# A change to a kernel

A Trainium2 kernel in raw Bass. Each change is traced through the code before it is run; then its result is given, and at the end why.

## The inputs

From the reference program:

~~~python
kernel_name = 'mk_gnn_resnorm_d2_gnn_r32_2594b8'
~~~

The reference program's inputs, by name, type and shape:

~~~text
x: float32 [3125, 16]
src: int32 [103125]
dst: int32 [103125]
edge_attr_13: float32 [103125, 13]
L0_gnn_W1: float32 [16, 16]
L0_gnn_b1: float32 [16]
L0_gnn_W2: float32 [16, 16]
L0_gnn_b2: float32 [16]
L1_gnn_fnet_w1: float32 [13, 32]
L1_gnn_fnet_b1: float32 [32]
L1_gnn_fnet_w2: float32 [32, 256]
L1_gnn_fnet_b2: float32 [256]
L1_gnn_gru_w_ih: float32 [48, 16]
L1_gnn_gru_w_hh: float32 [48, 16]
L1_gnn_gru_b_ih: float32 [48]
L1_gnn_gru_b_hh: float32 [48]
~~~

## The kernel

This version passes the check below. Parts that the changes do not touch are left out, as marked.

~~~python
import concourse.bass as bass
from concourse import mybir
from contextlib import ExitStack
NODES, FEAT, EDGES, EDGE_FEAT, HIDDEN = 3125, 16, 103125, 13, 32
P = 125
NT = NODES // P
# ... lines 7 to 26 stand in the diff
    with ctx:
        def sb(name, shape, dt=f32):
            return ctx.enter_context(nc.sbuf_tensor(name, shape, dt))
# ... lines 30 to 38 stand in the diff
        first_f = sb("first_f", [CH + 1, CHUNKS])
        ident = sb("ident", [P, P])
# ... lines 41 to 75 stand in the diff
        inv_deg = sb("inv_deg", [P, NT, 1])
# ... lines 77 to 79 left out
        flag_f = sb("flag_f", [1, 1])
# ... lines 81 to 93 stand in the diff
        dst_ready = sem("dst_ready")
        bases_ready = sem("bases_ready")
        flags_sum = sem("flags_sum")
        flag_ready = sem("flag_ready")
        v_step = sem("v_step")
        onehot_ready = sem("onehot_ready")
# ... lines 100 to 109 stand in the diff
        placed = sem("placed")
        added = sem("added")
        mlp_done = sem("mlp_done")
        hidden_ready = sem("hidden_ready")
# ... lines 114 to 116 left out
        g_hidden_copied = sem("g_hidden_copied")
        g_transposed = sem("g_transposed")
        g_hidden_ready = sem("g_hidden_ready")
        g_weights = sem("g_weights")
        g_prod_ready = sem("g_prod_ready")
        g_msg_ready = sem("g_msg_ready")
# ... lines 123 to 125 left out
        table_ready = sem("table_ready")
# ... lines 127 to 136 left out
        sqrt_in = sem("sqrt_in")
# ... lines 138 to 167 stand in the diff
                      (bih[:, :], bih_in.to_broadcast([P, GATES])), (bhh[:, :], bhh_in.to_broadcast([P, GATES]))]
# ... lines 169 to 183 stand in the diff
            sp.wait_ge(out_stored, 16)
        @block.gpsimd
        def _(pool):
            pool.wait_ge(flag_ready, 1)
            general = pool.value_load(flag_i[0:1, 0:1], min_val=0, max_val=1)
# ... lines 189 to 204 stand in the diff
                        pool.wait_ge(g_idx_ready, t + (1 + (ph - 1) * TILES))
                        pool.sem_inc(gather_turn, 1)
                        pool.indirect_dma_start(
                            out=g_x[:, :], out_offset=None, in_=tables[ph],
                            in_offset=bass.IndirectOffsetOnAxis(ap=g_idx[:, 0:1], axis=0)
                        ).then_inc(g_gathered[ph], 16)
                pool.nop()
# ... lines 212 to 235 stand in the diff
                if ph == GRU1:
                    act.wait_ge(hidden_ready, CHUNKS)
                if ph > DEG:
                    act.wait_ge(table_turned, ph)
                    for b in range(7):
                        w = min(4, NT - 4 * b) * P
# ... lines 242 to 254 stand in the diff
                with act.Else():
                    if ph == GCN1:
                        steps(act, relu_hidden)
# ... lines 258 to 264 stand in the diff
                    nc.scalar.activation(gate_i[:, :, 0:32], gate_i[:, :, 0:32], ACT.Sigmoid).then_inc(rz_out, 1)
# ... lines 266 to 271 left out
        def _(dve):
            chained = [0]
            def link(ins):
                chained[0] += 1
                ins.then_inc(v_step, 1)
                dve.wait_ge(v_step, chained[0])
# ... lines 278 to 289 stand in the diff
            from_chunk = hidden[:, TILES:2 * TILES]
            for n0, n1, b in ((0, half, 0), (half, TILES, 1)):
# ... lines 292 to 294 left out
                last = nc.vector.tensor_tensor(from_chunk[:, n0:n1].rearrange("p (c j) -> p c j", j=CH),
# ... lines 296 to 311 left out
            link(nc.vector.tensor_scalar(flag_f[:, :], bank[3][0:1, 0:1], 0.5, None, ALU.is_ge))
# ... lines 313 to 339 stand in the diff
                link(nc.vector.tensor_reduce(stat[:, :, :], y[:, :, :], AX.X, ALU.add))
# ... lines 341 to 344 left out
                nc.vector.tensor_scalar(var[:, :, :], var[:, :, :], 1.0 / FEAT, 1e-5, ALU.mult, ALU.add).then_inc(sqrt_in, 1)
                dve.wait_ge(sqrt_out, turn)
                link(nc.vector.reciprocal(var[:, :, :], var[:, :, :]))
                return nc.vector.tensor_tensor(to, y[:, :, :], var[:, :, :].to_broadcast([P, NT, FEAT]), ALU.mult)
# ... lines 349 to 376 stand in the diff
                        dve.wait_ge(mlp_done, CHUNKS)
                    with dve.Fori(0, TILES) as t:
                        if ph > DEG:
                            dve.wait_ge(g_blocks, t + (1 + ph * TILES))
# ... lines 381 to 387 stand in the diff
                                                           dst_f[:, ds(t, 1)], ALU.add, ALU.is_equal)
                        last.then_inc(g_wide_ready, 1)
                        if ph > DEG:
# ... lines 391 to 401 stand in the diff
                            part = acc[:, b * BLK:(b + 1) * BLK]
                            last = nc.vector.tensor_tensor(part, part, bank[b][0:FEAT, 0:BLK], ALU.add)
                        last.then_inc(g_added, 1)
                    dve.wait_ge(g_added, 1 + (ph + 1) * TILES)
                dve.nop().then_inc(node_free, 1)
                dve.wait_ge(node_sums, ph + 1)
                if ph == DEG:
                    count = bank[7][0:P, 0:NT * FEAT].rearrange("p (t f) -> p t f", f=FEAT)[:, :, 0:1]
                    nc.vector.tensor_scalar(stat[:, :, :], count, 1.0, None, ALU.max)
                    nc.vector.tensor_scalar(var[:, :, :], count, 1.0, None, ALU.add).then_inc(sqrt_in, 1)
                    dve.wait_ge(sqrt_out, 1)
                    link(nc.vector.reciprocal(dinv[:, :, :], var[:, :, :]))
                    link(nc.vector.reciprocal(inv_deg[:, :, :], stat[:, :, :]))
# ... lines 415 to 423 stand in the diff
                    dve.wait_ge(table_turned, ph)
                    if ph == GCN1:
                        link(nc.vector.tensor_scalar(y[:, :, :], y[:, :, :], 0.0, None, ALU.max))
                        nc.vector.tensor_tensor(table[:, :, :], y[:, :, :], dinv[:, :, :].to_broadcast([P, NT, FEAT]),
                                                ALU.mult).then_inc(table_ready, 1)
                    else:
# ... lines 430 to 435 stand in the diff
                    def bias(ap, w):
                        return ap.rearrange("p (o g) -> p o g", o=1).to_broadcast([P, NT, w])
                    for b in range(3):
# ... lines 439 to 442 left out
                        last = nc.vector.tensor_tensor(gate_h[:, t0:t1, :], bank[3 + b][0:P, 0:w].rearrange("p (t g) -> p t g", g=GATES),
# ... lines 444 to 446 left out
                    nc.vector.tensor_tensor(gate_i[:, :, 0:32], gate_i[:, :, 0:32], gate_h[:, :, 0:32], ALU.add).then_inc(rz_in, 1)
                    dve.wait_ge(rz_out, ph - GRU1 + 1)
                    link(nc.vector.tensor_tensor(gate_n[:, :, 0:16], gate_i[:, :, 0:16], gate_h[:, :, 32:48], ALU.mult))
                    nc.vector.tensor_tensor(gate_n[:, :, 0:16], gate_n[:, :, 0:16], gate_i[:, :, 32:48], ALU.add).then_inc(n_in, 1)
# ... lines 451 to 454 left out
                    if ph == GRU1:
# ... lines 456 to 461 stand in the diff
                        nc.vector.tensor_copy(y[:, :, :], z[:, :, :]).then_inc(out_ready, 1)
        @block.tensor
        def _(pe):
            mm = nc.tensor.matmul
            pe.wait_ge(dst_ready, 1)
            pe.wait_ge(consts_in, 16 * (N_CONSTS + 1))
# ... lines 468 to 470 left out
            mm(bank[2][0:SLOTS, 0:CHUNKS], slot_matrix[:, :], first_f[:, :], start=True, stop=True).then_inc(bases_ready, 1)
            pe.wait_ge(flags_sum, 1)
            mm(bank[3][0:1, 0:1], stat[:, 0, :], ones[:, 0:1], start=True, stop=True).then_inc(flags_sum, 1)
# ... lines 474 to 495 stand in the diff
                for j in range(CH):
                    if ph >= GRU1:
                        win = xwin[s][:, j * 128:(j + 1) * 128].rearrange("p (n i) -> p n i", i=FEAT)
                        for q in range(4):
# ... lines 500 to 511 stand in the diff
                    part = sums_sb[s][:, :].rearrange("p (m r) -> p r m", r=4)
                    for r in range(4):
                        mm(to, part[:, r, :], w2q[:, r, :], start=(r == 0), stop=False)
                    mm(to, xsum_sb[s][:, :], b2m[:, :], start=False, stop=True).then_inc(slotted, 1)
                else:
                    mm(to, xsum_sb[s][:, :], ident[0:FEAT, 0:FEAT], start=True, stop=True).then_inc(slotted, 1)
# ... lines 518 to 534 stand in the diff
                    for t in range(NT):
                        last = mm(bank[t // 4][0:FEAT, (t % 4) * P:(t % 4 + 1) * P], table[:, t, :], ident[:, :],
                                  start=True, stop=True)
# ... lines 538 to 571 stand in the diff
                        what = ones[:, 0:FEAT] if ph == DEG else g_x[:, :] if ph <= GCN2 else g_msg[:, :]
                        pe.wait_ge(g_wide_ready, t + (1 + ph * TILES))
                        pe.wait_ge(g_added, t + (1 + ph * TILES))
                        for b in range(BLOCKS):
                            last = mm(bank[b][0:FEAT, 0:BLK], what, wide[:, b * BLK:(b + 1) * BLK], start=True, stop=True)
                        last.then_inc(g_blocks, 1)
                pe.nop()
                pe.wait_ge(node_free, ph + 1)
                if ph == DEG:
                    for t in range(NT):
                        last = mm(bank[7][0:P, t * FEAT:(t + 1) * FEAT], acc_view(t), ident[0:FEAT, 0:FEAT], start=True, stop=True)
# ... lines 583 to 597 stand in the diff
    import concourse.bacc as bacc
    from concourse.bass_utils import run_bass_kernel_spmd
    def flat(name, shape):
        return np.ascontiguousarray(np.asarray(inputs[name]).reshape(shape))
    def turned(name, shape):
        return np.ascontiguousarray(np.asarray(inputs[name]).reshape(shape).T)
    slot_matrix = np.concatenate([np.kron(np.eye(CH), np.ones((1, WIN))), np.tile(np.arange(WIN), (1, CH))])
# ... lines 605 to 611 stand in the diff
        "gw1": flat("L0_gnn_W1", (FEAT, FEAT)), "gb1": flat("L0_gnn_b1", (1, FEAT)),
# ... lines 613 to 617 left out
        "iota": np.tile(np.arange(BLK, dtype=np.float32), (P, 1)),
# ... lines 619 to 627 left out
~~~

## The check

Each version is built for the chip and then run in the instruction-level simulator with its race detector on. The run must end, and the outputs must be finite and agree with the reference within bounds. A version can fail by a data race, a semaphore race, a deadlock, NaN or inf, wrong values, a read of memory that it has not written, or a refusal by the build. The simulator fills memory that was never written with NaN and refuses most reads of bytes that still belong to an earlier tile.

## Change 1, to the kernel above

~~~diff
--- before.py
+++ after.py
@@ -7,20 +7,25 @@
 TILES = EDGES // P
 CH = 11
 CHUNKS = TILES // CH
+POOL_T = 5
+PE_T = CH - POOL_T
+KEYS = 5
+EC = PE_T * P
 WIN = 8
 SLOTS = CH * WIN
 SPAN = 64
 BLK = 456
 BLOCKS = 7
 ACCW = BLK * BLOCKS
+BASE, TURN = 32, 64
 GATES = 3 * FEAT
 CW = CH * HIDDEN
 XW = CH * WIN * FEAT
-PAIRS = 34
+QUADS = 17
 DEG, GCN1, GCN2, GRU1, GRU2 = range(5)
-def gnn_kernel(nc, x_in, src_in, dst_in, first_in, edge_t, w1_in, b1_in, gw1_in, gb1_in, gw2_in, gb2_in,
+def gnn_kernel(nc, x_in, src_in, src_flat, keys_in, dst_in, first_in, edge_t, w1_in, b1_in, gw1_in, gb1_in, gw2_in, gb2_in,
                w2_in, b2_in, wih_t, whh_t, bih_in, bhh_in, ident_in, iota_in, slot_in, out):
-    f32, i32 = mybir.dt.float32, mybir.dt.int32
+    f32, i32, bf16, f16 = mybir.dt.float32, mybir.dt.int32, mybir.dt.bfloat16, mybir.dt.float16
     ALU, ACT, AX = mybir.AluOpType, mybir.ActivationFunctionType, mybir.AxisListType
     ds = bass.ds
     ctx = ExitStack()
@@ -30,9 +35,8 @@
         def sem(name):
             return ctx.enter_context(nc.semaphore(name))
         src_i = sb("src_i", [P, TILES], i32)
-        dst_i = sb("dst_i", [P, TILES], i32)
         dst_f = sb("dst_f", [P, TILES])
-        onehot = sb("onehot", [P, TILES, WIN])
+        onehot = sb("onehot", [P, TILES, WIN], bf16)
         hidden = sb("hidden", [P, TILES * HIDDEN])
         slot_node = sb("slot_node", [SLOTS, CHUNKS])
         first_i = sb("first_i", [CH, CHUNKS], i32)
@@ -41,35 +45,49 @@
         iota = sb("iota", [P, BLK])
         slot_matrix = sb("slot_matrix", [CH + 1, SLOTS])
         ones = sb("ones", [P, P])
+        ones_half = sb("ones_half", [P, FEAT], bf16)
         w1b1 = sb("w1b1", [EDGE_FEAT + 1, HIDDEN])
         w2q = sb("w2q", [128, 4, FEAT])
         b2m = sb("b2m", [FEAT, FEAT])
         w2row = sb("w2row", [HIDDEN, FEAT * FEAT])
-        b2row = sb("b2row", [1, FEAT * FEAT])
         gw = [sb("gw1", [FEAT, FEAT]), sb("gw2", [FEAT, FEAT])]
         gb = [sb("gb1", [P, FEAT]), sb("gb2", [P, FEAT])]
         wih = sb("wih", [FEAT, GATES])
-        whh = sb("whh", [FEAT, GATES])
+        whh = sb("whh", [TURN + FEAT, GATES])[TURN:TURN + FEAT, :]
+        gw_self = [sb(f"gw_self{k}", [TURN + FEAT, FEAT])[TURN:TURN + FEAT, :] for k in range(2)]
         bih = sb("bih", [P, GATES])
         bhh = sb("bhh", [P, GATES])
-        idx = [sb(f"idx{s}", [P, CH], i32) for s in range(2)]
-        xsrc = [sb(f"xsrc{s}", [P, CH, FEAT]) for s in range(2)]
+        keys = sb("keys", [P, KEYS])
+        low_hot = sb("low_hot", [P, TILES, KEYS], bf16)
+        idx = [sb(f"idx{s}", [P, POOL_T], i32) for s in range(4)]
+        xsrc = [sb(f"xsrc{s}", [P, CH, FEAT]) for s in range(4)]
+        key_row = [sb(f"key_row{s}", [P, EC], f16) for s in range(4)]
+        key_hot = [sb(f"key_hot{s}", [P, KEYS, EC], bf16) for s in range(2)]
+        window = [sb(f"window{s}", [P, SLOTS]) for s in range(2)]
         hidden_ring = [sb(f"hidden_ring{s}", [P, CW]) for s in range(2)]
         sums_sb = [sb(f"sums_sb{s}", [128, CW]) for s in range(2)]
         xsum_sb = [sb(f"xsum_sb{s}", [FEAT, SLOTS]) for s in range(2)]
         slots_sb = [sb(f"slots_sb{s}", [SLOTS, FEAT]) for s in range(2)]
         place = [sb(f"place{s}", [SLOTS, SPAN]) for s in range(2)]
+        dst_i = hidden[:, 6 * TILES:7 * TILES].bitcast(i32)
+        low_f, key_f, key_p = (hidden[:, k * TILES:(k + 1) * TILES] for k in (2, 3, 4))
+        key_f16 = hidden[:, 5 * TILES:6 * TILES].bitcast(f16)[:, 0:TILES]
         scratch = sb("scratch", [P, 3 * NT * GATES])
         edges_sb = [scratch[0:EDGE_FEAT + 1, s * CH * P:(s + 1) * CH * P] for s in range(2)]
         xwin = [scratch[:, s * XW:(s + 1) * XW] for s in range(2)]
         wide = scratch[:, 0:ACCW]
         gate_i, gate_h, gate_n = (scratch[:, k * NT * GATES:(k + 1) * NT * GATES]
                                   .rearrange("p (t g) -> p t g", g=GATES) for k in range(3))
-        acc = sb("acc", [FEAT, ACCW])
-        table_t = sb("table_t", [FEAT, NODES])
+        rows = sb("rows", [TURN + FEAT, ACCW])
+        acc = rows[0:FEAT, :]
+        table_t = rows[TURN:TURN + FEAT, 0:NODES]
+        first_dst = rows[BASE:BASE + 1, 0:TILES].bitcast(i32)
+        b2row = rows[BASE:BASE + 1, TILES:TILES + FEAT * FEAT]
         x0 = sb("x0", [P, NT, FEAT])
         x1 = sb("x1", [P, NT, FEAT])
         table = sb("table", [P, NT, FEAT])
+        parts = sb("parts", [P, 3, NT, FEAT], bf16)
+        picked = sb("picked", [P, PE_T, KEYS, FEAT])
         y = sb("y", [P, NT, FEAT])
         z = sb("z", [P, NT, FEAT])
         dinv = sb("dinv", [P, NT, 1])
@@ -81,13 +99,15 @@
         flag_i = sb("flag_i", [1, 1], i32)
         g_idx = sb("g_idx", [P, 1], i32)
         g_x = sb("g_x", [P, FEAT])
-        g_hidden = sb("g_hidden", [P, HIDDEN])
-        g_hidden_t = sb("g_hidden_t", [HIDDEN, P])
-        g_prod = sb("g_prod", [P, FEAT, FEAT])
+        g_hidden = hidden_ring[1][:, 0:HIDDEN]
+        g_hidden_t = hidden_ring[0][0:HIDDEN, 0:P]
+        g_prod = picked[:, :, :, :].rearrange("p j b f -> p (j b) f")[:, 0:FEAT, :]
         g_msg = sb("g_msg", [P, FEAT])
         bank = [ctx.enter_context(nc.psum_tensor(f"bank{i}", [128, 512], f32)) for i in range(8)]
-        sum_bank, slot_bank, place_bank, mlp_bank = bank[0:2], bank[2:4], bank[4:6], bank[6:8]
+        sum_bank, slot_bank, place_bank, pick_bank, mlp_bank = bank[0:2], bank[2:4], bank[4:6], bank[6], bank[7]
         tables = [None] + [nc.dram_tensor(f"table_dram{k}", [NODES, FEAT], f32).ap() for k in range(1, 5)]
+        keys_dram = nc.dram_tensor("keys_dram", [P, TILES], f16).ap()
+        keys_flat = keys_dram.rearrange("(o p) t -> o (p t)", o=1)
         ints_in = sem("ints_in")
         consts_in = sem("consts_in")
         edges_in = [sem(f"edges_in{s}") for s in range(2)]
@@ -100,10 +120,20 @@
         acc_zero = sem("acc_zero")
         idx_ready = sem("idx_ready")
         gather_turn = sem("gather_turn")
-        gathered = [None] + [[sem(f"gathered{k}_{s}") for s in range(2)] for k in range(1, 5)]
+        load_turn = sem("load_turn")
+        gathered = [None] + [[sem(f"gathered{k}_{s}") for s in range(4)] for k in range(1, 5)]
+        keys_made = sem("keys_made")
+        keys_stored = sem("keys_stored")
+        key_row_in = [sem(f"key_row_in{s}") for s in range(4)]
+        key_hot_ready = sem("key_hot_ready")
+        parts_ready = sem("parts_ready")
+        pick_done = sem("pick_done")
+        picked_low = sem("picked_low")
+        xsrc_ready = sem("xsrc_ready")
         xwin_ready = sem("xwin_ready")
         place_ready = sem("place_ready")
         summed = sem("summed")
+        window_copied = sem("window_copied")
         xsum_copied = sem("xsum_copied")
         slotted = sem("slotted")
         slots_copied = sem("slots_copied")
@@ -138,30 +168,38 @@
         sqrt_out = sem("sqrt_out")
         out_ready = sem("out_ready")
         out_stored = sem("out_stored")
-        N_CONSTS = 20
+        N_CONSTS = 23
+        SLOT_USES = [len(range(r, CHUNKS, 4)) for r in range(4)]
         ROOTS = (DEG, GCN2, GRU2)
         def steps(eng, step):
-            for c in range(5):
-                step(c, c % 2)
-            with eng.Fori(0, PAIRS) as i:
-                step(i * 2 + 5, 1)
-                step(i * 2 + 6, 0)
-            for c in (73, 74):
-                step(c, c % 2)
+            for c in range(4):
+                step(c, c % 2, c % 4, c // 4 + 1)
+            with eng.Fori(0, QUADS) as i:
+                for k in range(4, 8):
+                    step(i * 4 + k, k % 2, k % 4, i + (k // 4 + 1))
+            for c in (72, 73, 74):
+                step(c, c % 2, c % 4, c // 4 + 1)
+        def later(c, n):
+            return not isinstance(c, int) or c >= n
+        def within(c, ahead):
+            return not isinstance(c, int) or c + ahead < CHUNKS
         def acc_view(t):
             return acc[:, 0:NODES].rearrange("f (p t) -> f t p", t=NT)[:, t, :]
         block = ctx.enter_context(nc.Block())
         @block.sync
         def _(sp):
-            sp.dma_start(dst_i[:, :], dst_in).then_inc(ints_in, 16)
+            sp.dma_start(dst_i, dst_in).then_inc(ints_in, 16)
             sp.dma_start(first_i[:, :], first_in).then_inc(ints_in, 16)
+            sp.dma_start(first_dst, dst_in[0:1, :]).then_inc(ints_in, 16)
             sp.dma_start(src_i[:, :], src_in).then_inc(ints_in, 16)
-            loads = [(ident[:, :], ident_in), (iota[:, :], iota_in), (slot_matrix[:, :], slot_in),
+            sp.dma_start(low_f.bitcast(i32), src_flat).then_inc(ints_in, 16)
+            loads = [(ident[:, :], ident_in), (iota[:, :], iota_in), (keys[:, :], keys_in), (slot_matrix[:, :], slot_in),
                      (x0[:, :, :], x_in.rearrange("(p t) f -> p t f", t=NT)),
                      (w1b1[0:EDGE_FEAT, :], w1_in), (w1b1[EDGE_FEAT:EDGE_FEAT + 1, :], b1_in),
-                     (b2m[:, :], b2_in.rearrange("a (i o) -> (a i) o", o=FEAT)), (b2row[:, :], b2_in),
+                     (b2m[:, :], b2_in.rearrange("a (i o) -> (a i) o", o=FEAT)), (b2row, b2_in),
                      (w2row[:, :], w2_in), (gw[0][:, :], gw1_in), (gw[1][:, :], gw2_in),
-                     (wih[:, :], wih_t), (whh[:, :], whh_t)]
+                     (wih[:, :], wih_t), (whh, whh_t),
+                     (gw_self[0], gw1_in), (gw_self[1], gw2_in)]
             loads += [(w2q[q * HIDDEN:(q + 1) * HIDDEN, :, :],
                        w2_in[:, q * 64:(q + 1) * 64].rearrange("k (i o) -> k i o", o=FEAT)) for q in range(4)]
             loads += [(gb[0][:, :], gb1_in.to_broadcast([P, FEAT])), (gb[1][:, :], gb2_in.to_broadcast([P, FEAT])),
@@ -169,15 +207,38 @@
             assert len(loads) == N_CONSTS + 1
             for to, what in loads:
                 sp.dma_start(to, what).then_inc(consts_in, 16)
+            sp.wait_ge(keys_made, 1)
+            sp.dma_start(keys_dram, key_f16).then_inc(keys_stored, 16)
+            sp.wait_ge(keys_stored, 16)
+            def load_keys(ph, c, r):
+                if later(c, 4):
+                    sp.wait_ge(key_hot_ready, c + ((ph - GCN1) * CHUNKS - 3))
+                    sp.sem_inc(load_turn, 1)
+                sp.dma_start(key_row[r][:, :], keys_flat[:, ds(c * (CH * P) + POOL_T * P, EC)].to_broadcast([P, EC])
+                             ).then_inc(key_row_in[r], 16)
             def load_edges(c, s):
-                if not isinstance(c, int) or c >= 2:
+                if later(c, 2):
                     sp.wait_ge(mlp_done, c - 1)
+                    sp.sem_inc(load_turn, 1)
                 sp.dma_start(edges_sb[s][0:EDGE_FEAT, :], edge_t[:, ds(c * (CH * P), CH * P)]).then_inc(edges_in[s], 16)
+            sp.wait_ge(flag_ready, 1)
+            general = sp.value_load(flag_i[0:1, 0:1], min_val=0, max_val=1)
             for k in range(1, 5):
                 sp.wait_ge(table_ready, k)
                 sp.dma_start(tables[k].rearrange("(p t) f -> p t f", t=NT), table[:, :, :]).then_inc(table_stored, 16)
-                if k == GCN1:
-                    steps(sp, load_edges)
+                def step(c, s, r, n):
+                    if within(c, 2):
+                        load_keys(k, c + 2, (r + 2) % 4)
+                    if k == GCN1:
+                        load_edges(c, s)
+                with sp.If(general < 1):
+                    load_keys(k, 0, 0)
+                    load_keys(k, 1, 1)
+                    steps(sp, step)
+                with sp.Else():
+                    if k == GCN1:
+                        steps(sp, lambda c, s, r, n: load_edges(c, s))
+                sp.nop()
             sp.wait_ge(table_stored, 64)
             sp.wait_ge(out_ready, 1)
             sp.dma_start(out.rearrange("(p t) f -> p t f", t=NT), y[:, :, :]).then_inc(out_stored, 16)
@@ -189,16 +250,16 @@
             for ph in range(GCN1, GRU2 + 1):
                 pool.wait_ge(table_stored, 16 * ph)
                 with pool.If(general < 1):
-                    def gather(c, s):
+                    def gather(c, s, r, n):
                         pool.wait_ge(idx_ready, c + (1 + (ph - 1) * CHUNKS))
-                        if not isinstance(c, int) or c >= 2:
-                            pool.wait_ge(summed, c + (ph * CHUNKS - 1))
+                        if later(c, 4):
+                            pool.wait_ge(summed, c + (ph * CHUNKS - 3))
                         pool.sem_inc(gather_turn, 1)
-                        for j in range(CH):
+                        for j in range(POOL_T):
                             pool.indirect_dma_start(
-                                out=xsrc[s][:, j, :], out_offset=None, in_=tables[ph],
-                                in_offset=bass.IndirectOffsetOnAxis(ap=idx[s][:, j:j + 1], axis=0)
-                            ).then_inc(gathered[ph][s], 16)
+                                out=xsrc[r][:, j, :], out_offset=None, in_=tables[ph],
+                                in_offset=bass.IndirectOffsetOnAxis(ap=idx[r][:, j:j + 1], axis=0)
+                            ).then_inc(gathered[ph][r], 16)
                     steps(pool, gather)
                 with pool.Else():
                     with pool.Fori(0, TILES) as t:
@@ -212,24 +273,30 @@
         @block.scalar
         def _(act):
             act.wait_ge(flag_ready, 1)
+            act.wait_ge(onehot_ready, 1)
             general = act.value_load(flag_i[0:1, 0:1], min_val=0, max_val=1)
-            def relu_hidden(c, s):
+            def relu_hidden(c, s, r, n):
                 act.wait_ge(mlp_done, c + 1)
-                nc.scalar.activation(hidden[:, ds(c * CW, CW)], mlp_bank[s][0:P, 0:CW], ACT.Relu).then_inc(hidden_ready, 1)
+                nc.scalar.activation(hidden[:, ds(c * CW, CW)], mlp_bank[0:P, 0:CW], ACT.Relu).then_inc(hidden_ready, 1)
             def copy_hidden(ph, c, s):
-                if not isinstance(c, int) or c >= 2:
+                if later(c, 2):
                     act.wait_ge(summed, c + (ph * CHUNKS - 1))
                 nc.scalar.activation(hidden_ring[s][:, :], hidden[:, ds(c * CW, CW)], ACT.Copy).then_inc(hidden_copied, 1)
+            def copy_window(ph, c, s):
+                if later(c, 2):
+                    act.wait_ge(summed, c + (ph * CHUNKS - 1))
+                nc.scalar.activation(window[s][:, :].rearrange("p (j n) -> p j n", n=WIN), onehot[:, ds(c * CH, CH), :], ACT.Copy
+                                     ).then_inc(window_copied, 1)
             def copy_sums(ph, c, s):
                 act.wait_ge(summed, c + (1 + ph * CHUNKS))
-                if not isinstance(c, int) or c >= 2:
+                if later(c, 2):
                     act.wait_ge(slotted, c + (ph * CHUNKS - 1))
                 if ph >= GRU1:
                     nc.scalar.activation(sums_sb[s][:, :], sum_bank[s][:, 0:CW], ACT.Copy)
                 nc.scalar.activation(xsum_sb[s][:, :], sum_bank[s][0:FEAT, CW:CW + SLOTS], ACT.Copy).then_inc(xsum_copied, 1)
             def copy_slots(ph, c, s):
                 act.wait_ge(slotted, c + (1 + ph * CHUNKS))
-                if not isinstance(c, int) or c >= 2:
+                if later(c, 2):
                     act.wait_ge(placed, c + (ph * CHUNKS - 1))
                 nc.scalar.activation(slots_sb[s][:, :], slot_bank[s][0:SLOTS, 0:FEAT], ACT.Copy).then_inc(slots_copied, 1)
             for ph in range(DEG, GRU2 + 1):
@@ -242,13 +309,15 @@
                         last = nc.scalar.activation(table_t[:, 4 * b * P:4 * b * P + w], bank[b][0:FEAT, 0:w], ACT.Copy)
                     last.then_inc(table_t_ready, 1)
                 with act.If(general < 1):
-                    def step(c, s):
+                    def step(c, s, r, n):
                         if ph == GCN1:
-                            relu_hidden(c, s)
+                            relu_hidden(c, s, r, n)
+                        if ph > DEG:
+                            copy_window(ph, c, s)
                         if ph >= GRU1:
                             copy_hidden(ph, c, s)
                         copy_sums(ph, c, s)
-                        if not isinstance(c, int) or c >= 1:
+                        if later(c, 1):
                             copy_slots(ph, c - 1, 1 - s)
                     steps(act, step)
                     copy_slots(ph, CHUNKS - 1, 0)
@@ -258,7 +327,7 @@
                     if ph >= GRU1:
                         with act.Fori(0, TILES) as t:
                             act.wait_ge(g_transposed, t + (2 + (ph - GRU1) * TILES))
-                            nc.scalar.activation(g_hidden_t[:, :], bank[7][0:HIDDEN, 256:256 + P], ACT.Copy).then_inc(g_hidden_ready, 1)
+                            nc.scalar.activation(g_hidden_t, bank[7][0:HIDDEN, 256:256 + P], ACT.Copy).then_inc(g_hidden_ready, 1)
                 act.nop()
                 if ph >= GRU1:
                     act.wait_ge(rz_in, ph - GRU1 + 1)
@@ -278,12 +347,24 @@
             for free in (g_blocks, g_added, g_transposed, g_prod_ready):
                 dve.sem_inc(free, 1)
             nc.vector.memset(ones[:, :], 1.0)
+            nc.vector.memset(ones_half[:, :], 1.0)
             link(nc.vector.memset(first_f[:, :], 1.0))
-            dve.wait_ge(ints_in, 48)
+            dve.wait_ge(ints_in, 80)
             nc.vector.tensor_copy(first_f[0:CH, :], first_i[:, :])
-            nc.vector.tensor_copy(dst_f[:, :], dst_i[:, :]).then_inc(dst_ready, 1)
+            nc.vector.tensor_copy(dst_f[:, :], dst_i).then_inc(dst_ready, 1)
             dve.wait_ge(dst_ready, 1)
             dve.wait_ge(consts_in, 16 * (N_CONSTS + 1))
+            for src, twice in ((low_f.bitcast(i32), key_f), (src_i[:, :], key_p)):
+                link(nc.vector.tensor_copy(twice, src))
+                link(nc.vector.tensor_scalar(twice, twice, -2.0, 1.0 / KEYS, ALU.add, ALU.mult))
+                link(nc.vector.tensor_scalar(twice, twice, 12582912.0, None, ALU.add))
+                link(nc.vector.tensor_scalar(twice, twice, -12582912.0, None, ALU.add))
+            nc.vector.tensor_copy(key_f16, key_f).then_inc(keys_made, 1)
+            link(nc.vector.tensor_copy(low_f, src_i[:, :]))
+            link(nc.vector.scalar_tensor_tensor(low_f, key_p, -float(KEYS), low_f, ALU.mult, ALU.add))
+            link(nc.vector.tensor_tensor(low_hot[:, :, :], low_f.rearrange("p (t o) -> p t o", o=1).to_broadcast([P, TILES, KEYS]),
+                                         iota[:, 0:KEYS].rearrange("p (o w) -> p o w", o=1).to_broadcast([P, TILES, KEYS]),
+                                         ALU.is_equal))
             dve.wait_ge(bases_ready, 1)
             half = 35 * CH
             rel = hidden[:, 0:TILES]
@@ -313,27 +394,59 @@
             link(nc.vector.tensor_copy(flag_i[:, :], flag_f[:, :]))
             dve.nop().then_inc(flag_ready, 1)
             general = dve.value_load(flag_i[0:1, 0:1], min_val=0, max_val=1)
-            def add_placed(ph, c, s):
-                first = dve.value_load(dst_i[0:1, ds(c * CH, 1) if not isinstance(c, int) else slice(c * CH, c * CH + 1)],
-                                       min_val=0, max_val=NODES - 1)
+            def window_first(c):
+                return dve.value_load(first_dst[0:1, ds(c * CH, 1)], min_val=0, max_val=NODES - 1)
+            def add_placed(ph, c, s, first):
                 dve.wait_ge(placed, c + (1 + ph * CHUNKS))
-                if not isinstance(c, int) or c >= 1:
+                if later(c, 1):
                     dve.wait_ge(added, c + ph * CHUNKS)
-                window = acc[:, ds(first, SPAN)]
-                nc.vector.tensor_tensor(window, window, place_bank[s][0:FEAT, 0:SPAN], ALU.add).then_inc(added, 1)
+                nodes = acc[:, ds(first, SPAN)]
+                nc.vector.tensor_tensor(nodes, nodes, place_bank[s][0:FEAT, 0:SPAN], ALU.add).then_inc(added, 1)
+            def take_idx(ph, c, r, n):
+                if later(c, 4):
+                    dve.wait_ge(gathered[ph][r], (n - 1) * (16 * POOL_T))
+                nc.vector.tensor_copy(idx[r][:, :], src_i[:, ds(c * CH, POOL_T)]).then_inc(idx_ready, 1)
+            def make_key_hot(ph, c, s, r, n):
+                dve.wait_ge(key_row_in[r], (n + (ph - GCN1) * SLOT_USES[r]) * 16)
+                if later(c, 2):
+                    dve.wait_ge(pick_done, c + ((ph - GCN1) * CHUNKS - 1))
+                for a in range(KEYS):
+                    last = nc.vector.tensor_scalar(key_hot[s][:, a, :], key_row[r][:, :], keys[:, a:a + 1], None, ALU.is_equal)
+                last.then_inc(key_hot_ready, 1)
+            def pick_low(ph, c, r):
+                dve.wait_ge(pick_done, c + (1 + (ph - GCN1) * CHUNKS))
+                if later(c, 4):
+                    dve.wait_ge(summed, c + (ph * CHUNKS - 3))
+                if later(c, 1):
+                    dve.wait_ge(xsrc_ready, c + (ph - GCN1) * CHUNKS)
+                nc.vector.tensor_tensor(
+                    picked[:, :, :, :].rearrange("p j b f -> p (j b) f"),
+                    pick_bank[0:P, 0:PE_T * KEYS * FEAT].rearrange("p (m f) -> p m f", f=FEAT),
+                    low_hot[:, ds(c * CH + POOL_T, PE_T), :].rearrange("p j (b o) -> p (j b) o", o=1)
+                    .to_broadcast([P, PE_T * KEYS, FEAT]), ALU.mult).then_inc(picked_low, 1)
+                dve.wait_ge(picked_low, c + (1 + (ph - GCN1) * CHUNKS))
+                nc.vector.tensor_reduce(xsrc[r][:, POOL_T:CH, :], picked[:, :, :, :].rearrange("p j b f -> p j f b"),
+                                        AX.X, ALU.add).then_inc(xsrc_ready, 1)
+            def split_table():
+                link(nc.vector.tensor_copy(parts[:, 0, :, :], table[:, :, :]))
+                link(nc.vector.tensor_tensor(z[:, :, :], table[:, :, :], parts[:, 0, :, :], ALU.subtract))
+                link(nc.vector.tensor_copy(parts[:, 1, :, :], z[:, :, :]))
+                link(nc.vector.tensor_tensor(z[:, :, :], z[:, :, :], parts[:, 1, :, :], ALU.subtract))
+                nc.vector.tensor_copy(parts[:, 2, :, :], z[:, :, :]).then_inc(parts_ready, 1)
             def make_place(ph, c, s):
-                if not isinstance(c, int) or c >= 2:
+                if later(c, 2):
                     dve.wait_ge(placed, c + (ph * CHUNKS - 1))
                 nc.vector.tensor_scalar(place[s][:, :], iota[0:SLOTS, 0:SPAN], slot_node[:, ds(c, 1)], None,
                                         ALU.is_equal).then_inc(place_ready, 1)
-            def widen(ph, c, s, users):
-                dve.wait_ge(gathered[ph][s], users * (16 * CH))
+            def widen(ph, c, s, r, n):
+                dve.wait_ge(gathered[ph][r], n * (16 * POOL_T))
                 if ph >= GRU1:
-                    if not isinstance(c, int) or c >= 2:
+                    dve.wait_ge(xsrc_ready, c + (1 + (ph - GCN1) * CHUNKS))
+                    if later(c, 2):
                         dve.wait_ge(summed, c + (ph * CHUNKS - 1))
                     nc.vector.tensor_tensor(
                         xwin[s].rearrange("p (j n i) -> p j n i", n=WIN, i=FEAT),
-                        xsrc[s][:, :, :].rearrange("p j (o i) -> p j o i", o=1).to_broadcast([P, CH, WIN, FEAT]),
+                        xsrc[r][:, :, :].rearrange("p j (o i) -> p j o i", o=1).to_broadcast([P, CH, WIN, FEAT]),
                         onehot[:, ds(c * CH, CH), :].rearrange("p j (n o) -> p j n o", o=1).to_broadcast([P, CH, WIN, FEAT]),
                         ALU.mult).then_inc(xwin_ready, 1)
             def normalise(to, turn):
@@ -349,28 +462,29 @@
             for ph in range(DEG, GRU2 + 1):
                 link(nc.vector.memset(acc[:, :], 0.0))
                 with dve.If(general < 1):
-                    def step(c, s, users):
+                    def step(c, s, r, n):
+                        if ph > DEG and within(c, 2):
+                            make_key_hot(ph, c + 2, s, (r + 2) % 4, n + (r + 2) // 4)
+                        if later(c, 2):
+                            first = window_first(c - 2)
                         if ph > DEG:
-                            if c is not None and not (isinstance(c, int) and c == CHUNKS - 1):
-                                other = users - 1 if s == 0 else users
-                                if not isinstance(c, int) or c >= 1:
-                                    dve.wait_ge(gathered[ph][1 - s], other * (16 * CH))
-                                nc.vector.tensor_copy(idx[1 - s][:, :], src_i[:, ds(c * CH + CH, CH)]).then_inc(idx_ready, 1)
-                            widen(ph, c, s, users)
+                            if within(c, 3):
+                                take_idx(ph, c + 3, (r + 3) % 4, n + (r + 3) // 4)
+                            widen(ph, c, s, r, n)
                         make_place(ph, c, s)
-                        if not isinstance(c, int) or c >= 2:
-                            add_placed(ph, c - 2, s)
+                        if later(c, 2):
+                            add_placed(ph, c - 2, s, first)
+                        if ph > DEG and within(c, 1):
+                            pick_low(ph, c + 1, (r + 1) % 4)
                     if ph > DEG:
-                        nc.vector.tensor_copy(idx[0][:, :], src_i[:, 0:CH]).then_inc(idx_ready, 1)
-                    for c in range(5):
-                        step(c, c % 2, c // 2 + 1)
-                    with dve.Fori(0, PAIRS) as i:
-                        step(i * 2 + 5, 1, i + 3)
-                        step(i * 2 + 6, 0, i + 4)
+                        for c in range(3):
+                            take_idx(ph, c, c, 1)
+                        make_key_hot(ph, 0, 0, 0, 1)
+                        make_key_hot(ph, 1, 1, 1, 1)
+                        pick_low(ph, 0, 0)
+                    steps(dve, step)
                     for c in (73, 74):
-                        step(c, c % 2, c // 2 + 1)
-                    add_placed(ph, 73, 1)
-                    add_placed(ph, 74, 0)
+                        add_placed(ph, c, c % 2, window_first(c))
                     dve.wait_ge(added, (ph + 1) * CHUNKS)
                 with dve.Else():
                     if ph == GCN1:
@@ -381,7 +495,7 @@
                             nc.vector.tensor_copy(g_idx[:, :], src_i[:, ds(t, 1)]).then_inc(g_idx_ready, 1)
                         if ph >= GRU1:
                             dve.wait_ge(g_transposed, t + (1 + (ph - GRU1) * TILES))
-                            nc.vector.tensor_copy(g_hidden[:, :], hidden[:, ds(t * HIDDEN, HIDDEN)]).then_inc(g_hidden_copied, 1)
+                            nc.vector.tensor_copy(g_hidden, hidden[:, ds(t * HIDDEN, HIDDEN)]).then_inc(g_hidden_copied, 1)
                         dve.wait_ge(g_blocks, t + (1 + ph * TILES))
                         for b in range(BLOCKS):
                             last = nc.vector.tensor_scalar(wide[:, b * BLK:(b + 1) * BLK], iota[:, :], float(b * BLK),
@@ -391,11 +505,11 @@
                             dve.wait_ge(g_gathered[ph], t * 16 + 16)
                         if ph >= GRU1:
                             dve.wait_ge(g_weights, t + (1 + (ph - GRU1) * TILES))
-                            nc.vector.tensor_tensor(g_prod[:, :, :], bank[7][0:P, 0:FEAT * FEAT].rearrange("p (i o) -> p i o", o=FEAT),
+                            nc.vector.tensor_tensor(g_prod, bank[7][0:P, 0:FEAT * FEAT].rearrange("p (i o) -> p i o", o=FEAT),
                                                     g_x[:, :].rearrange("p (i o) -> p i o", o=1).to_broadcast([P, FEAT, FEAT]),
                                                     ALU.mult).then_inc(g_prod_ready, 1)
                             dve.wait_ge(g_prod_ready, t + (2 + (ph - GRU1) * TILES))
-                            nc.vector.tensor_reduce(g_msg[:, :], g_prod[:, :, :].rearrange("p i o -> p o i"), AX.X, ALU.add).then_inc(g_msg_ready, 1)
+                            nc.vector.tensor_reduce(g_msg[:, :], g_prod.rearrange("p i o -> p o i"), AX.X, ALU.add).then_inc(g_msg_ready, 1)
                         dve.wait_ge(g_blocks, t + (2 + ph * TILES))
                         dve.wait_ge(g_added, t + (1 + ph * TILES))
                         for b in range(BLOCKS):
@@ -415,9 +529,13 @@
                     link(nc.vector.memset(scratch[0:EDGE_FEAT + 1, 0:2 * CH * P], 1.0))
                     nc.vector.tensor_tensor(table[:, :, :], x0[:, :, :], dinv[:, :, :].to_broadcast([P, NT, FEAT]),
                                             ALU.mult).then_inc(table_ready, 1)
+                    dve.wait_ge(table_ready, 1)
+                    split_table()
                 elif ph <= GCN2:
-                    conv = bank[7][0:P, 0:NT * FEAT].rearrange("p (t f) -> p t f", f=FEAT)
-                    link(nc.vector.tensor_tensor(y[:, :, :], conv, dinv[:, :, :].to_broadcast([P, NT, FEAT]), ALU.mult))
+                    edges_part, self_part = (bank[b][0:P, 0:NT * FEAT].rearrange("p (t f) -> p t f", f=FEAT) for b in (7, 6))
+                    link(nc.vector.tensor_copy(y[:, :, :], edges_part))
+                    link(nc.vector.tensor_tensor(y[:, :, :], y[:, :, :], self_part, ALU.add))
+                    link(nc.vector.tensor_tensor(y[:, :, :], y[:, :, :], dinv[:, :, :].to_broadcast([P, NT, FEAT]), ALU.mult))
                     link(nc.vector.tensor_tensor(y[:, :, :], y[:, :, :], gb[ph - GCN1][:, :].rearrange("p (o f) -> p o f", o=1)
                                                  .to_broadcast([P, NT, FEAT]), ALU.add))
                     dve.wait_ge(table_stored, 16 * ph)
@@ -430,6 +548,8 @@
                         link(nc.vector.tensor_tensor(y[:, :, :], y[:, :, :], x0[:, :, :], ALU.add))
                         link(normalise(x1[:, :, :], 2))
                         nc.vector.tensor_copy(table[:, :, :], x1[:, :, :]).then_inc(table_ready, 1)
+                    dve.wait_ge(table_ready, ph + 1)
+                    split_table()
                 else:
                     def wide3(ap, w):
                         return ap.to_broadcast([P, NT, w])
@@ -456,6 +576,8 @@
                         dve.wait_ge(table_stored, 16 * ph)
                         dve.wait_ge(table_turned, ph)
                         nc.vector.tensor_copy(table[:, :, :], y[:, :, :]).then_inc(table_ready, 1)
+                        dve.wait_ge(table_ready, ph + 1)
+                        split_table()
                     else:
                         link(nc.vector.tensor_tensor(y[:, :, :], y[:, :, :], x1[:, :, :], ALU.add))
                         link(normalise(z[:, :, :], 3))
@@ -474,22 +596,35 @@
             pe.wait_ge(flag_ready, 1)
             general = pe.value_load(flag_i[0:1, 0:1], min_val=0, max_val=1)
             pe.wait_ge(onehot_ready, 1)
-            def edge_mlp(c, s, users):
-                pe.wait_ge(edges_in[s], users * 16)
-                if not isinstance(c, int) or c >= 2:
-                    pe.wait_ge(hidden_ready, c - 1)
+            def edge_mlp(c, s, r, n):
+                pe.wait_ge(edges_in[s], (n * 2 - 1 + r // 2) * 16)
+                if later(c, 1):
+                    pe.wait_ge(hidden_ready, c)
                 for j in range(CH):
-                    last = mm(mlp_bank[s][0:P, j * HIDDEN:(j + 1) * HIDDEN], edges_sb[s][:, j * P:(j + 1) * P],
+                    last = mm(mlp_bank[0:P, j * HIDDEN:(j + 1) * HIDDEN], edges_sb[s][:, j * P:(j + 1) * P],
                               w1b1[:, :], start=True, stop=True)
                 last.then_inc(mlp_done, 1)
-            def window_sums(ph, c, s, users):
-                if not isinstance(c, int) or c >= 2:
+            def pick(ph, c, s):
+                pe.wait_ge(key_hot_ready, c + (1 + (ph - GCN1) * CHUNKS))
+                if later(c, 1):
+                    pe.wait_ge(picked_low, c + (ph - GCN1) * CHUNKS)
+                for j in range(PE_T):
+                    to = pick_bank[0:P, j * KEYS * FEAT:(j + 1) * KEYS * FEAT]
+                    for a in range(KEYS):
+                        for k in range(3):
+                            last = mm(to, key_hot[s][:, a, j * P:(j + 1) * P], parts[:, k, a * KEYS:(a + 1) * KEYS, :],
+                                      start=(a == 0 and k == 0), stop=(a == KEYS - 1 and k == 2))
+                last.then_inc(pick_done, 1)
+            def window_sums(ph, c, s, r, n):
+                if later(c, 2):
                     pe.wait_ge(xsum_copied, c + (ph * CHUNKS - 1))
                 if ph == DEG:
-                    mm(sum_bank[s][0:FEAT, CW:CW + SLOTS], ones[:, 0:FEAT], onehot[:, ds(c * CH, CH), :],
+                    mm(sum_bank[s][0:FEAT, CW:CW + SLOTS], ones_half[:, :], onehot[:, ds(c * CH, CH), :],
                        start=True, stop=True).then_inc(summed, 1)
                     return
-                pe.wait_ge(gathered[ph][s], users * (16 * CH))
+                pe.wait_ge(gathered[ph][r], n * (16 * POOL_T))
+                pe.wait_ge(window_copied, c + (1 + (ph - GCN1) * CHUNKS))
+                pe.wait_ge(xsrc_ready, c + (1 + (ph - GCN1) * CHUNKS))
                 if ph >= GRU1:
                     pe.wait_ge(xwin_ready, c + (1 + (ph - GRU1) * CHUNKS))
                     pe.wait_ge(hidden_copied, c + (1 + (ph - GRU1) * CHUNKS))
@@ -500,12 +635,12 @@
                             mm(sum_bank[s][q * 32:(q + 1) * 32, j * 32:(j + 1) * 32],
                                hidden_ring[s][:, j * HIDDEN:(j + 1) * HIDDEN], win[:, :, q * 4:(q + 1) * 4],
                                start=True, stop=True, tile_position=(0, 32 * q))
-                    last = mm(sum_bank[s][0:FEAT, CW + j * WIN:CW + (j + 1) * WIN], xsrc[s][:, j, :],
-                              onehot[:, ds(c * CH + j, 1), :], start=True, stop=True)
+                    last = mm(sum_bank[s][0:FEAT, CW + j * WIN:CW + (j + 1) * WIN], xsrc[r][:, j, :],
+                              window[s][:, j * WIN:(j + 1) * WIN], start=True, stop=True)
                 last.then_inc(summed, 1)
             def slot_sums(ph, c, s):
                 pe.wait_ge(xsum_copied, c + (1 + ph * CHUNKS))
-                if not isinstance(c, int) or c >= 2:
+                if later(c, 2):
                     pe.wait_ge(slots_copied, c + (ph * CHUNKS - 1))
                 to = slot_bank[s][0:SLOTS, 0:FEAT]
                 if ph >= GRU1:
@@ -518,17 +653,9 @@
             def place_slots(ph, c, s):
                 pe.wait_ge(slots_copied, c + (1 + ph * CHUNKS))
                 pe.wait_ge(place_ready, c + (1 + ph * CHUNKS))
-                if not isinstance(c, int) or c >= 2:
+                if later(c, 2):
                     pe.wait_ge(added, c + (ph * CHUNKS - 1))
                 mm(place_bank[s][0:FEAT, 0:SPAN], slots_sb[s][:, :], place[s][:, :], start=True, stop=True).then_inc(placed, 1)
-            def pe_steps(step):
-                for c in range(5):
-                    step(c, c % 2, c // 2 + 1)
-                with pe.Fori(0, PAIRS) as i:
-                    step(i * 2 + 5, 1, i + 3)
-                    step(i * 2 + 6, 0, i + 4)
-                for c in (73, 74):
-                    step(c, c % 2, c // 2 + 1)
             for ph in range(DEG, GRU2 + 1):
                 if ph > DEG:
                     pe.wait_ge(table_ready, ph)
@@ -538,34 +665,39 @@
                     last.then_inc(table_turned, 1)
                     pe.wait_ge(table_t_ready, ph)
                 with pe.If(general < 1):
-                    def step(c, s, users):
+                    def step(c, s, r, n):
+                        if ph > DEG and within(c, 1):
+                            pick(ph, c + 1, 1 - s)
                         if ph == GCN1:
-                            edge_mlp(c, s, users)
-                        window_sums(ph, c, s, users)
-                        if not isinstance(c, int) or c >= 1:
+                            edge_mlp(c, s, r, n)
+                        window_sums(ph, c, s, r, n)
+                        if later(c, 1):
                             slot_sums(ph, c - 1, 1 - s)
-                        if not isinstance(c, int) or c >= 2:
+                        if later(c, 2):
                             place_slots(ph, c - 2, s)
                     if ph == GRU1:
                         pe.wait_ge(hidden_ready, CHUNKS)
-                    pe_steps(step)
+                    if ph > DEG:
+                        pe.wait_ge(parts_ready, ph)
+                        pick(ph, 0, 0)
+                    steps(pe, step)
                     slot_sums(ph, 74, 0)
                     place_slots(ph, 73, 1)
                     place_slots(ph, 74, 0)
                 with pe.Else():
                     if ph == GCN1:
-                        pe_steps(edge_mlp)
+                        steps(pe, edge_mlp)
                         pe.wait_ge(hidden_ready, CHUNKS)
                     with pe.Fori(0, TILES) as t:
                         if ph >= GRU1:
                             pe.wait_ge(g_prod_ready, t + (1 + (ph - GRU1) * TILES))
                             pe.wait_ge(g_hidden_copied, t + (1 + (ph - GRU1) * TILES))
-                            mm(bank[7][0:HIDDEN, 256:256 + P], g_hidden[:, :], ident[:, :],
+                            mm(bank[7][0:HIDDEN, 256:256 + P], g_hidden, ident[:, :],
                                start=True, stop=True).then_inc(g_transposed, 1)
                             pe.wait_ge(g_hidden_ready, t + (1 + (ph - GRU1) * TILES))
                             weights = bank[7][0:P, 0:FEAT * FEAT]
-                            mm(weights, g_hidden_t[:, :], w2row[:, :], start=True, stop=False)
-                            mm(weights, ones[0:1, :], b2row[:, :], start=False, stop=True).then_inc(g_weights, 1)
+                            mm(weights, g_hidden_t, w2row[:, :], start=True, stop=False)
+                            mm(weights, ones[BASE:BASE + 1, :], b2row, start=False, stop=True).then_inc(g_weights, 1)
                             pe.wait_ge(g_msg_ready, t + (1 + (ph - GRU1) * TILES))
                         if ph > DEG:
                             pe.wait_ge(g_gathered[ph], t * 16 + 16)
@@ -583,15 +715,15 @@
                     last.then_inc(node_sums, 1)
                 elif ph <= GCN2:
                     for t in range(NT):
-                        to = bank[7][0:P, t * FEAT:(t + 1) * FEAT]
-                        mm(to, acc_view(t), gw[ph - GCN1][:, :], start=True, stop=False)
-                        last = mm(to, table_t[:, t * P:(t + 1) * P], gw[ph - GCN1][:, :], start=False, stop=True)
+                        at = slice(t * FEAT, (t + 1) * FEAT)
+                        mm(bank[7][0:P, at], acc_view(t), gw[ph - GCN1][:, :], start=True, stop=True)
+                        last = mm(bank[6][0:P, at], table_t[:, t * P:(t + 1) * P], gw_self[ph - GCN1], start=True, stop=True)
                     last.then_inc(node_sums, 1)
                 else:
                     for t in range(NT):
                         at = slice((t % 10) * GATES, (t % 10 + 1) * GATES)
                         mm(bank[t // 10][0:P, at], acc_view(t), wih[:, :], start=True, stop=True)
-                        last = mm(bank[3 + t // 10][0:P, at], table_t[:, t * P:(t + 1) * P], whh[:, :], start=True, stop=True)
+                        last = mm(bank[3 + t // 10][0:P, at], table_t[:, t * P:(t + 1) * P], whh, start=True, stop=True)
                     last.then_inc(node_sums, 1)
 def kernel(**inputs):
     import numpy as np
@@ -605,7 +737,8 @@
     slot_matrix[0] -= 1
     arrays = {
         "x": flat("x", (NODES, FEAT)),
-        "src": turned("src", (TILES, P)), "dst": turned("dst", (TILES, P)),
+        "src": turned("src", (TILES, P)), "src_flat": flat("src", (P, TILES)),
+        "keys": np.arange(P * KEYS, dtype=np.float32).reshape(P, KEYS), "dst": turned("dst", (TILES, P)),
         "first": np.ascontiguousarray(np.asarray(inputs["dst"])[::P].reshape(CHUNKS, CH).T),
         "edge_t": turned("edge_attr_13", (EDGES, EDGE_FEAT)),
         "w1": flat("L1_gnn_fnet_w1", (EDGE_FEAT, HIDDEN)), "b1": flat("L1_gnn_fnet_b1", (1, HIDDEN)),
~~~

### Trace

1. The hunks in order.
 - Constants: POOL_T=5, PE_T=6, KEYS=5, EC=750, QUADS=17.
 - SBUF: onehot becomes bf16. New: ones_half, gw_self×2, keys, low_hot, key_row×4, key_hot×2, window×2, parts, picked. `rows` holds acc (partitions 0–15), b2row and first_dst (partition 32) and table_t (64–79). dst_i, low_f, key_f, key_p and key_f16 alias `hidden`; g_hidden, g_hidden_t and g_prod alias other tiles.
 - PSUM: pick_bank = bank 6, mlp_bank = bank 7 alone.
 - Semaphores: load_turn, gathered×4, key_row_in×4, keys_made, keys_stored, key_hot_ready, pick_done, picked_low, xsrc_ready, window_copied, parts_ready.
 - `steps` becomes four-fold. SP loads key rows; pool gathers 5 tiles; act copies windows; dve builds key_hot and picks; pe picks by matmul. The self part of GCN goes to bank 6.

2. Loop shape: c=0..3, then Fori 17 with k=4..7 gives 4..71, then 72,73,74. In the body k%2 and k%4 match c, and n = i+k//4+1 = i+2 for k=4..7, while c=4i+k gives c//4+1 = i+2. TILES=825, CHUNKS=75, EC=6·125=750. SLOT_USES = 19,19,19,18. All agree.

3. Constants count. Before `loads +=`: ident, iota, keys, slot_matrix, x0, two w1b1, b2m, b2row, w2row, gw×2, wih, whh, gw_self×2 = 16. Then 4 w2q = 20, and gb×2, bih, bhh = 24 = N_CONSTS+1. The assert holds. ints_in has five DMAs, 80, and dve waits for 80.

4. SBUF bytes per partition, large ones: hidden 825·32·4 = 105600; onehot 825·8·2 = 13200; src_i and dst_f 6600; low_hot 8250; scratch 3·25·48·4 = 14400; rows 3192·4 = 12768; key_row 4·1500 = 6000; key_hot 2·7500 = 15000; xsrc 4·704 = 2816; window 704; hidden_ring 2816; sums_sb 2816; picked 6·5·16·4 = 1920; parts 2400; x0,x1,table,y,z 8000; iota 1824; w2row 1024; ident, ones 1000; slot_node 300, first_i and first_f 600; place 512; xsum 704; w2q 256; gw, gb, wih, whh, gw_self, bih, bhh about 1200; others about 1400. The sum is about 212000 against roughly 212992 for 208 KiB. This is within 5 KiB, so bytes are needed.

5. Exact sum. src_i 3300, dst_f 3300 (6600), onehot 13200 (19800), hidden 105600 (125400), slot_node 300, first_i 300, first_f 300 (126300), ident 500, iota 1824, slot_matrix 352, ones 500, ones_half 32 (129508), w1b1 128, w2q 256, b2m 64, w2row 1024 (130980), gw 128, gb 128, wih 192, whh 192, gw_self 128, bih 192, bhh 192 (132132), keys 20, low_hot 8250 (140402), idx 80, xsrc 2816, key_row 6000, key_hot 15000, window 704 (165002), hidden_ring 2816, sums_sb 2816, xsum 704, slots_sb 128, place 512 (171978), scratch 14400, rows 12768 (199146), x0, x1, table 4800, parts 2400, picked 1920, y, z 3200 (211466), dinv, stat, var, inv_deg 400, worst 16, flags 8, g_idx 4, g_x 64, g_msg 64: 212022. That leaves about 800 bytes under about 212,800. Some lines are omitted (77–79, three lines, presumably stat, var and worst, already counted). Rounding each of some 75 tensors to 32 bytes adds: src/dst 28 each, slot_node and firsts 20 each, ident and ones 12 each, keys 12, low_hot 6, four key_row 4 each, two key_hot 8 each, idx 12 each, dinv group 28 each, small ones about 28 each. Those total near 500, still under. It fits, narrowly.

6. Aliases in `hidden`: rel at 0..825, from_chunk at 825..1650, dst_i at 6·825, keys at 2..5. All are setup only. The key DMA reads key_f16 and relu writes `hidden` at GCN1. Is the DMA read ordered before that write? SP waits keys_stored 16 before any edge load; edges_in precedes mlp_done, which act awaits. For dve's own setup reads of dst_i, rel and low_f, act waits onehot_ready and flag_ready. Closed. low_f's load arrives under ints_in 80, waited before use.

7. Key arithmetic. (src−2)/5 rounded by the 1.5·2^23 magic constant gives floor(src/5), since (src−2)/5 lies within ±0.4 of it. The added key arithmetic links one by one, except the copy into key_f16, which increments keys_made. Keys run 0..624, exact in f16. key_f16 converts floats to f16, 825 elements inside 825 floats. low = src−5·key, in 0..4.

8. Row order: keys_flat at c·1375+625 for 750 elements. src_flat is row-major, so flat edge e = tile·125+p. Tile 11c+5 starts there, so column j·125+q of key_row is edge q of tile 11c+5+j. key_hot[p,a,col] = (key == 5p+a). parts[p,k,t,:] holds node 25p+t; picking t = 5a..5a+4 gives node 25p+5a+low. key 5p+a covers nodes 25p+5a..+4. Correct.

9. Pick precision: three bf16 parts give 24 bits; the one-hot is exact. PSUM output is 80 floats per j, 480 in all, in one bank. Groups run one after another on disjoint columns, so each `start` clears bits only after the earlier group has ended. to is [125,80]; the rhs is [125,5,16]. Both operands bf16.

10. Mixed dtype matmul: DEG uses ones_half with onehot bf16; GCN uses xsrc f32 with window f32 copied by act. Both match. In general mode `wide` is f32 with `ones` f32. The onehot writer is shown only partly; 0/1 fits bf16.

11. Start partitions: acc_view at partition 0 with gw at 0; table_t at 64 with gw_self and whh at 64. ones[32:33] with b2row at 32. Is table_t written by act from bank partitions 0–15 to 64–79? That is an ordinary output start. GCN splits edges and self into banks 7 and 6, avoiding row tiles 0 and 64 in the same bank; GRU uses banks 0–2 against 3–5. DVE copies one before adding the other, so only one PSUM input each.

12. rows: acc memset covers 0–15 only; first_dst at columns 0..824 and b2row at 825..1080, disjoint. Register loads read first_dst after ints_in 80 on dve.

13. Deadlock: dve order before the loop is take_idx 0..2, make_key_hot 0 and 1, pick_low 0. pe: pick(0), then step 0: pick(1) waits key_hot_ready 2 and picked_low 1, both supplied. dve step 0: make_key_hot(2) waits key_row_in[2] and pick_done 1 (c−1=1). SP loads c=2 in step 0 with no wait; c=4 needs key_hot_ready 1. take_idx(3), widen waits gathered, make_place, pick_low(1) waits pick_done 2. pe window_sums(0) waits xsrc_ready 1. Step 2 dve: make_key_hot(4) waits pick_done 3; pe's pick(3) occurs in its step 2, pick(2) in step 1 needs picked_low 2 from dve step 0. pe step 1 before pick(2) ends step 0 with window_sums(0), needing act window 0. Then dve step 1's make_key_hot(3) needs pick_done 2. Fine. dve step 3: pick_low(4) needs pick_done 5 from pe step 3 and summed 1. add_placed(c−2) at dve step c waits placed c−1, from pe step c, which needs picked_low c, made in dve step c−1, and pick(c+1) needs key_hot c+2, made in dve step c−2+... make_key_hot(c+1) at step c−1. No cycle. SP edges: c+2 keys load waits key_hot_ready c−1, load_edges waits mlp_done c−1. Its DMA for key c+2 precedes the edge load c; pe step c needs both, each wait already met.

14. Semaphore ambiguity: key_row_in[r] in flight twice? Slot r's reload waits key_hot_ready, so the previous count was consumed. gathered[r] carries 5 DMAs at once, waited in full at 80·n; the next use waits on summed c−3, which follows that wait. take_idx(c) waits (n−1)·80 before overwriting idx. edges_in: n·2−1+r//2: c=0→1, 2→2, 4→3. Good.

15. Race on xsrc: pool writes columns 0–4 and pick_low 5–10; for c≥4 both wait summed c−4+1. In GRU, widen reads xsrc on dve before xwin_ready, and pe's summed waits for that. In phase starts (c<4) earlier reads are ended: pool waits table_stored of the new table; pick_low is after added and node_sums.

16. picked: multiply waits xsrc_ready of the previous reduce; reduce waits picked_low. parts: split_table at phase end rewrites after all picks were awaited by pick_low. Does pe observe it? parts_ready, ph. z is rewritten in split_table; in GRU1, z may be in use by lines 451–454, same engine and linked. GCN2's normalise uses z too, on the same engine and linked. The table DMA and transposes only read table, and split_table also reads. Mlp bank 7: pe waits hidden_ready c for chunk c. Bank 7 at GCN1 start: DEG count was read before table_ready. Bank 6, table transposes: act has copied before table_t_ready, awaited by pe.

17. Window copies by act: slot reuse waits summed c−1; across phases act has passed slotted for chunk 74, which follows xsum. Bank collisions: in the picks, pick_bank is used by pe and dve, handed over by pick_done and back by picked_low. sum_bank pe/act are handed over by xsum_copied; in GRU copy_sums' two reads stay on act before the increment, in order.

18. Broadcast DMA of a DRAM row to 125 partitions and the new sp value_load after flag_ready are usual. keys_dram write precedes its reads by keys_stored. key_row last chunk: 74·1375+625+750 = 103125, the exact end.

19. In the general branch SP skips key loads and dve skips picks, consistently; act, pe, pool and SP all branch on one flag. Edge MLP in this branch is supplied by SP's `Else`. g_hidden_t [32,125] fits hidden_ring's 352 columns; g_prod takes 16 of picked's 30 rows.

20. Nothing printed breaks. The riskiest accesses are the SBUF total, a few hundred bytes under the limit, and the xsrc ring, closed by `dve.wait_ge(summed, c + (ph * CHUNKS - 3))`. A pass is forecast, with residual doubt about unseen lines and builder rules.

Verdict before the run: it passes the check (chance of passing: 71 in 100).

### Result

The version passed the check.

## Why change 1 passed

A near version failed with a data race:

~~~text
RaceCondition: Single-core race (core 0)
WRITE(picked) without proper synchronization with prior op READ(picked) which is DVE instruction #212, but this WRITE is only synchronized with DVE instructions through #211.
Prior Instruction I-2909 : DVE TensorReduce wait:S[picked_low]>=1 out=[dt.float32@xsrc0_set+80:[[176, 125], [1, 96]]] in=[dt.float32@picked_set:[[480, 125], [80, 6], [1, 16], [16, 5]]] op=AluOpType.add axis=AxisListType.X  update:S[xsrc_ready]++1
[cut]
~~~

From that version to this one:

~~~diff
--- before.py
+++ after.py
@@ -418,4 +418,6 @@
                 if later(c, 4):
                     dve.wait_ge(summed, c + (ph * CHUNKS - 3))
+                if later(c, 1):
+                    dve.wait_ge(xsrc_ready, c + (ph - GCN1) * CHUNKS)
                 nc.vector.tensor_tensor(
                     picked[:, :, :, :].rearrange("p j b f -> p (j b) f"),
@@ -531,6 +533,8 @@
                     split_table()
                 elif ph <= GCN2:
-                    conv = bank[7][0:P, 0:NT * FEAT].rearrange("p (t f) -> p t f", f=FEAT)
-                    link(nc.vector.tensor_tensor(y[:, :, :], conv, dinv[:, :, :].to_broadcast([P, NT, FEAT]), ALU.mult))
+                    edges_part, self_part = (bank[b][0:P, 0:NT * FEAT].rearrange("p (t f) -> p t f", f=FEAT) for b in (7, 6))
+                    link(nc.vector.tensor_copy(y[:, :, :], edges_part))
+                    link(nc.vector.tensor_tensor(y[:, :, :], y[:, :, :], self_part, ALU.add))
+                    link(nc.vector.tensor_tensor(y[:, :, :], y[:, :, :], dinv[:, :, :].to_broadcast([P, NT, FEAT]), ALU.mult))
                     link(nc.vector.tensor_tensor(y[:, :, :], y[:, :, :], gb[ph - GCN1][:, :].rearrange("p (o f) -> p o f", o=1)
                                                  .to_broadcast([P, NT, FEAT]), ALU.add))
@@ -712,7 +716,7 @@
                 elif ph <= GCN2:
                     for t in range(NT):
-                        to = bank[7][0:P, t * FEAT:(t + 1) * FEAT]
-                        mm(to, acc_view(t), gw[ph - GCN1][:, :], start=True, stop=False)
-                        last = mm(to, table_t[:, t * P:(t + 1) * P], gw_self[ph - GCN1], start=False, stop=True)
+                        at = slice(t * FEAT, (t + 1) * FEAT)
+                        mm(bank[7][0:P, at], acc_view(t), gw[ph - GCN1][:, :], start=True, stop=True)
+                        last = mm(bank[6][0:P, at], table_t[:, t * P:(t + 1) * P], gw_self[ph - GCN1], start=True, stop=True)
                     last.then_inc(node_sums, 1)
                 else:
~~~

The place most likely to break is the single `picked` buffer, which every `pick_low` rewrites. The multiply writes it, `dve.wait_ge(picked_low, ...)` orders the reduce after that write, and the reduce reads it and increments `xsrc_ready`. The next multiply must also come after that read. The other waits inside `pick_low` do not cover it: `pick_done` for chunk c follows the earlier `picked_low` increments and, through the `window_sums` that PE has already issued, at most the reduce of chunk c-2, and `summed, c + (ph * CHUNKS - 3)` reaches only chunks four back.

The line that closes it is `dve.wait_ge(xsrc_ready, c + (ph - GCN1) * CHUNKS)` under `later(c, 1)`. At c=1 in GCN1 it waits for 1, the reduce of chunk 0. At c=0 of a later phase, the wait on `added` has already covered the last reduce through `summed`, since `window_sums` waits for `xsrc_ready`.

The near version lacked that line; the other two hunks split the GCN sums over banks 7 and 6 and do not touch `picked`. Its message names the read as DVE instruction #212, the `TensorReduce` that updates `xsrc_ready`, and says the write was ordered only through #211. The write is likely the next chunk's multiply and #211 likely the previous one.

The deciding rule, from the message, is that program order on DVE does not order a write after an earlier read. The Trainium skill's VectorE page measures unsafe read-after-write without a semaphore but does not say the same of this write-after-read, so harm on a chip is not run.

The trace in hindsight. The forecast was right. Step 16 decided it: "multiply waits xsrc_ready of the previous reduce" is the line whose absence failed the near version, though step 20 named other accesses as the riskiest.

Step 13 is false in "which needs picked_low c": `pick(c + 1)` waits for c+1 in GCN1, the increment made by `pick_low(c)`. Its "pe step c needs both" is also false: that step picks chunk c+1, so it needs key row c+1, while key row c+2 serves DVE step c.

Step 5 guessed the 32-byte rounding and the tensors on left-out lines. Its "two key_hot 8 each" is false: 7500 bytes round up to 7520, which adds 20 each; the total near 500 still stands. Step 16 rested on left-out lines for `z`. The pass settles the SBUF fit and the absence of deadlock in the simulated run. The branch not taken there is not run.

To carry over. When one scratch buffer is rewritten each step by a multiply and read by a reduce on the same engine, check that the next write comes after a wait that covers the reduce, such as one on the reduce's own increment, and not only on the increment of the earlier write.
